# A change to a kernel

A Trainium2 kernel in raw Bass. Each change is traced through the code before it is run; then its result is given, and at the end why.

## The inputs

From the reference program:

~~~python
kernel_name = 'mk_dlrm_tower_d1_rec_r8_c971e3'
~~~

The reference program's inputs, by name, type and shape:

~~~text
dense_ctx: float32 [512, 16]
ids: int32 [512, 32]
tbl_0: float32 [12500, 32]
tbl_1: float32 [1000, 32]
tbl_2: float32 [1000, 32]
tbl_3: float32 [12500, 32]
tbl_4: float32 [125000, 32]
tbl_5: float32 [125000, 32]
tbl_6: float32 [125000, 32]
tbl_7: float32 [12500, 32]
tbl_8: float32 [1250, 32]
tbl_9: float32 [12500, 32]
tbl_10: float32 [12500, 32]
tbl_11: float32 [125000, 32]
tbl_12: float32 [125000, 32]
tbl_13: float32 [1250, 32]
tbl_14: float32 [12500, 32]
tbl_15: float32 [125000, 32]
tbl_16: float32 [12500, 32]
tbl_17: float32 [1250, 32]
tbl_18: float32 [1250, 32]
tbl_19: float32 [125000, 32]
tbl_20: float32 [1250, 32]
tbl_21: float32 [1250, 32]
tbl_22: float32 [1000, 32]
tbl_23: float32 [1250, 32]
tbl_24: float32 [1250, 32]
tbl_25: float32 [1250, 32]
tbl_26: float32 [1250, 32]
tbl_27: float32 [1000, 32]
tbl_28: float32 [1000, 32]
tbl_29: float32 [1000, 32]
tbl_30: float32 [1000, 32]
tbl_31: float32 [1000, 32]
W_top1: float32 [272, 512]
b_top1: float32 [512]
W_top2: float32 [512, 256]
b_top2: float32 [256]
W_top3: float32 [256, 1]
L0_rec_filter_0: float32 [1, 1024, 128]
L0_rec_filter_1: float32 [1, 4096, 128]
~~~

## The kernel

This version passes the check below. Lines that stand in the diff are not repeated here, as marked.

~~~python
from contextlib import ExitStack
import concourse.bass as bass
from concourse import mybir
F32 = mybir.dt.float32
F32R = mybir.dt.float32r
I32 = mybir.dt.int32
U32 = mybir.dt.uint32
ALU = mybir.AluOpType
ACT = mybir.ActivationFunctionType
AX = mybir.AxisListType
P = 128
FIELDS = 32
DIM = 32
MAPS = 128
GROUPS = 4
PER_GROUP = DIM // GROUPS
HALF = PER_GROUP // 2
COLS = HALF * P
HQ, HI = 8, 4
MQ, MJ = 16, 8
SHIFTS = 16
ST = 4
NJ = 3
CJ = MJ - NJ
# ... lines 25 to 33 stand in the diff
    B = ids.shape[0]
    TILES = B // P
    STRIPS = TILES * 2 * GROUPS
    CTX = dense_t.shape[0]
    N1, N2 = w_top1.shape[1], w_top2.shape[1]
    M1, M2 = N1 // P, N2 // P
    x_rows = nc.dram_tensor("x_rows", [STRIPS, 2 * FIELDS, COLS], F32).ap()
    cur0_rows = nc.dram_tensor("cur0_rows", [2, MAPS, COLS], F32).ap()
    with ExitStack() as ctx:
        def sb(name, shape, dt=F32):
            return ctx.enter_context(nc.sbuf_tensor(name, shape, dt))
        def psum(name, shape):
            return ctx.enter_context(nc.psum_tensor(name, shape, F32))
        def sem(name):
            return ctx.enter_context(nc.semaphore(name))
        ids_sb = sb("ids_sb", [P, TILES, FIELDS], I32)
        emb = sb("emb", [P, TILES * FIELDS * DIM])
        ident = sb("ident", [P, P])
        xt = sb("xt", [P, 2, COLS])
        w0 = sb("w0", [P, ST, MAPS])
        w0_far = sb("w0_far", [3 * FIELDS, MAPS], F32R)
        w1_sb = sb("w1_sb", [P, HI, NJ, MAPS])
        w1_hi = sb("w1_hi", [P, HI, CJ, MAPS], F32R)
        w1_lo = sb("w1_lo", [P, HI, CJ, MAPS], F32R)
        x_shift = sb("x_shift", [P, ST, COLS])
        x_four = sb("x_four", [P, COLS])
# ... lines 60 to 75 stand in the diff
        w0a, w0b = z[:, 0, :, 0:MAPS], z[:, 1, :, 0:MAPS]
        w0_far_raw = z[0:3 * FIELDS, 0, 0, MAPS:2 * MAPS]
        w1_raw = z_whole[:].rearrange("p r i c -> p (r i c)")[:, 0:HI * CJ * MAPS].rearrange(
            "p (i j n) -> p i j n", i=HI, n=MAPS)
        h1, h2, y_sb = z[:, 0, 0:M1, 0:B], z[:, 1, 0:M2, 0:B], z_whole[0:1, 0, 0, 0:B]
        pooled = emb[:, 0:2 * B].rearrange("p (l b) -> p l b", l=2)
        wt1 = emb[:, 2 * B:2 * B + 2 * N1].rearrange("p (k n) -> p k n", k=2)
# ... lines 83 to 89 stand in the diff
        ps_top = ps_rep
        ids_in = sem("ids_in")
        ident_in = sem("ident_in")
        w0_in = sem("w0_in")
        w1_in = sem("w1_in")
        w1_raw_in = sem("w1_raw_in")
        top_in = sem("top_in")
        gathered = [sem(f"gathered{t}") for t in range(TILES)]
        w_high = sem("w_high")
        w_ready = sem("w_ready")
        x_turned = sem("x_turned")
        x_copied = sem("x_copied")
        x_stored = [sem(f"x_stored{s}") for s in range(2)]
        shift_in = sem("shift_in")
        rep_in = [sem(f"rep_in{s}") for s in range(2)]
        cur0_rep_in = [sem(f"cur0_rep_in{s}") for s in range(2)]
        z_ready = sem("z_ready")
# ... lines 107 to 126 stand in the diff
        y_stored = sem("y_stored")
# ... lines 128 to 156 stand in the diff
            return z_index(STRIPS if isinstance(a, int) and a == STRIPS else 1, k) % RING
        block = ctx.enter_context(nc.Block())
        @block.gpsimd
        def _(pool):
            def gather(t):
                tile = emb[:, t * FIELDS * DIM:(t + 1) * FIELDS * DIM].rearrange("p (f d) -> p f d", d=DIM)
                for f in range(FIELDS):
                    nc.gpsimd.indirect_dma_start(
                        out=tile[:, f, :], out_offset=None, in_=tables[f],
# ... lines 166 to 226 stand in the diff
                s = half_tile % 2
                sp.wait_ge(x_copied, half_tile + 1)
                strips = x_rows[half_tile * GROUPS:(half_tile + 1) * GROUPS]
# ... lines 230 to 235 stand in the diff
                sp.wait_ge(cur0_stored, (a + 1) * DMA)
                rows = cur0_rows[s].rearrange("(q j) c -> q (j c)", j=MJ)
                sp.dma_start(
# ... lines 239 to 244 stand in the diff
                for a, src, step_h, step_s in ((w0a, w0_wide, 2 * FIELDS + 1, 1),
                                               (w0b, w0_tall, FIELDS + 1, FIELDS)):
                    sp.dma_start(
                        a[sq * FIELDS:(sq + 1) * FIELDS],
                        bass.AP(src.tensor, ST * sq * step_s * MAPS,
                                [[step_h * MAPS, FIELDS], [step_s * MAPS, ST], [1, MAPS]]),
                    ).then_inc(w0_in, DMA)
            sp.dma_start(w0_far_raw, bass.AP(w0_wide.tensor, SHIFTS * MAPS,
                                             [[0, 3], [(2 * FIELDS + 1) * MAPS, FIELDS], [1, MAPS]]),
                         ).then_inc(w0_in, DMA)
            w1_v = w1.rearrange("o (hq i mq jm) n -> (o hq) mq i (jm n)", hq=HQ, i=HI, mq=MQ)
            for hq in range(HQ):
                rows = slice(hq * MQ, (hq + 1) * MQ)
                sp.dma_start(w1_raw[rows].rearrange("p i j n -> p i (j n)"),
                             w1_v[hq, :, :, NJ * MAPS:]).then_inc(w1_raw_in, DMA)
# ... lines 260 to 271 stand in the diff
            sp.dma_start(wt1_ctx, w_top1[2 * P:2 * P + CTX]).then_inc(top_in, DMA)
            sp.dma_start(wt2, w_top2.rearrange("(k p) n -> p k n", p=P)).then_inc(top_in, DMA)
            with nc.allow_non_contiguous_dma(reason="a few hundred bias and column words"):
                sp.dma_start(wt3[:], w_top3.rearrange("(k p) o -> p (k o)", p=P)).then_inc(top_in, DMA)
# ... lines 276 to 284 stand in the diff
        @block.scalar
        def _(act):
            def copy_x(t):
                for s in range(2):
# ... lines 289 to 390 stand in the diff
                nc.scalar.activation(h1[:, m, :], ps_top[:, m % 2, 0:B], ACT.Relu,
                                     bias=bt1[:, m:m + 1]).then_inc(top_act, 1)
            for m in range(M2):
                act.wait_ge(top_sum, M1 + m + 1)
                nc.scalar.activation(h2[:, m, :], ps_top[:, m % 2, 0:B], ACT.Relu,
                                     bias=bt2[:, m:m + 1]).then_inc(top_act, 1)
            act.wait_ge(top_sum, M1 + M2 + 1)
            nc.scalar.copy(y_sb, ps_top[0:1, 0, 0:B]).then_inc(top_act, 1)
        @block.vector
# ... lines 400 to 454 stand in the diff
            nc.vector.tensor_tensor(w0[:], w0a, w0b, ALU.add).then_inc(w_ready, 1)
            dve.wait_ge(w_high, 1)
            low = slice(FIELDS, 2 * FIELDS)
            nc.vector.tensor_tensor(w0_far[low], w0_far_raw[low], w0_far[low],
                                    ALU.subtract).then_inc(w_ready, 1)
            dve.wait_ge(w_high, 2)
# ... lines 461 to 473 stand in the diff
                pe.wait_ge(gathered[t], FIELDS * DMA)
# ... lines 475 to 484 stand in the diff
                early = a if isinstance(a, int) else STRIPS
# ... lines 486 to 511 stand in the diff
                    last.then_inc(halves_used if halved else z_used, 1)
            def step(a, s):
                layer1(a, s)
                layer2(a - 1, 1 - s)
            pe.wait_ge(ident_in, DMA)
            turn_x(0)
            pe.wait_ge(w_ready, 4)
            layer1(0, 0)
            pe.wait_ge(w1_in, HQ * DMA)
            for a in range(1, TURN_STEP + TILES):
                if a > TURN_STEP:
                    turn_x(a - TURN_STEP)
                step(a, a % 2)
            with pe.Fori(3, STRIPS // 2 - 1) as k:
                step(2 * k + 1, 1)
                step(2 * k + 2, 0)
            step(STRIPS - 1, 1)
            layer2(STRIPS - 1, 1)
            pe.wait_ge(top_in, TOP_DMAS * DMA)
            pe.wait_ge(folded, 4 * TILES)
            for m in range(M1):
                cols = slice(m * P, (m + 1) * P)
                if m >= 2:
                    pe.wait_ge(top_act, m - 1)
                bank = ps_top[:, m % 2, 0:B]
                nc.tensor.matmul(bank, wt1[:, 0, cols], pooled[:, 0, :], start=True, stop=False)
                nc.tensor.matmul(bank, wt1[:, 1, cols], pooled[:, 1, :], start=False, stop=False)
                nc.tensor.matmul(bank, wt1_ctx[:, cols], ctx_sb, start=False, stop=True).then_inc(top_sum, 1)
            for m in range(M2):
                pe.wait_ge(top_act, M1)
                for k in range(M1):
                    last = nc.tensor.matmul(ps_top[:, m % 2, 0:B], wt2[:, k, m * P:(m + 1) * P], h1[:, k, :],
                                            start=(k == 0), stop=(k == M1 - 1))
                last.then_inc(top_sum, 1)
            pe.wait_ge(top_act, M1 + M2)
            for k in range(M2):
                last = nc.tensor.matmul(ps_top[0:1, 0, 0:B], wt3[:, k:k + 1], h2[:, k, :],
                                        start=(k == 0), stop=(k == M2 - 1))
            last.then_inc(top_sum, 1)
def kernel(**inputs):
    import numpy as np
    import concourse.bacc as bacc
    from concourse.bass_utils import run_bass_kernel_spmd
    nc = bacc.Bacc("TRN2", target_bir_lowering=False, num_devices=1)
    arrays = {}
    def dram_in(name, a):
        a = np.ascontiguousarray(a)
        arrays[name] = a
        return nc.dram_tensor(name, a.shape, mybir.dt.from_np(a.dtype), kind="ExternalInput").ap()
    filter_0 = np.asarray(inputs["L0_rec_filter_0"]).reshape(FIELDS, FIELDS, MAPS)
    dense_t = dram_in("dense_t", np.asarray(inputs["dense_ctx"]).T)
    ids = dram_in("ids_in", inputs["ids"])
    tables = [dram_in(f"tbl_{f}", inputs[f"tbl_{f}"]) for f in range(FIELDS)]
    top = [dram_in(n, inputs[n]) for n in ("W_top1", "b_top1", "W_top2", "b_top2", "W_top3")]
    w0_wide = dram_in("w0_wide", np.concatenate([filter_0, filter_0], axis=1))
    w0_tall = dram_in("w0_tall", np.concatenate([filter_0, filter_0], axis=0))
    w1 = dram_in("w1", inputs["L0_rec_filter_1"])
    identity = dram_in("identity", np.eye(P, dtype=np.float32))
    out = nc.dram_tensor("y", (inputs["ids"].shape[0], 1), F32, kind="ExternalOutput").ap()
    build_cin_tower(nc, dense_t, ids, tables, *top, w0_wide, w0_tall, w1, identity, out)
    r = run_bass_kernel_spmd(nc, [arrays], core_ids=[0])
    return r.results[0]["y"]
~~~

## The check

Each version is built for the chip and then run in the instruction-level simulator with its race detector on. The run must end, and the outputs must be finite and agree with the reference within bounds. A version can fail by a data race, a semaphore race, a deadlock, NaN or inf, wrong values, a read of memory that it has not written, or a refusal by the build. The simulator fills memory that was never written with NaN and refuses most reads of bytes that still belong to an earlier tile. The race detector takes semaphore waits and drains, with what follows from them, as order. Queue order serves between TensorE's matmuls and transposes, except in the row-tile case below; on another engine it does not order a compute instruction's write after an earlier compute instruction's read, whatever the distance. It also counts as data races, when nothing orders them, two engines on one PSUM bank and 32-partition quadrant, reads included; two matmuls from different row tiles of one tiling mode into one bank and quadrant; and two Pool instructions in which different Q7 cores both read or both write the same 16 partitions, the cores being counted from each operand's start partition. A wait on an engine's compute instruction covers its earlier compute instructions. Most reads of SBUF or PSUM bytes last written under another tensor's name are refused, padding included.

## Change 1, to the kernel above

~~~diff
--- before.py
+++ after.py
@@ -25,9 +25,10 @@
 NATIVE = NJ + 1
 ORDER = [(True, 0), (False, 0), (True, 1), (False, 1), (True, 2), (False, 2), (True, 3), (True, 4)]
 RING = 2
-BANKS = 2
-POOL_HALVES = 4
-POOL_FROM = 4
+DEEP = 3
+PASSES = 1 + MJ
+BANKS = 3
+POOL_FROM = 5
 DMA = 16
 def build_cin_tower(nc: bass.Bass, dense_t, ids, tables, w_top1, b_top1, w_top2, b_top2, w_top3,
                     w0_wide, w0_tall, w1, identity, out):
@@ -60,16 +61,14 @@
         x_far = sb("x_far", [3 * FIELDS, COLS])
         x_rep = sb("x_rep", [P, 2, HI, COLS])
         cur0 = sb("cur0", [P, 2, COLS])
-        cur1 = sb("cur1", [P, 2, COLS])
         cur0_rep = sb("cur0_rep", [P, 2, MJ, COLS])
         z = sb("z", [P, RING, HI, COLS])
-        z_whole = sb("z_whole", [P, RING, HI, COLS])
-        z_hi = sb("z_hi", [P, 2, HI, COLS], F32R)
-        z_lo = sb("z_lo", [P, 2, HI, COLS], F32R)
+        z_whole = sb("z_whole", [P, DEEP, HI, COLS])
+        z_hi = sb("z_hi", [P, DEEP, HI, COLS], F32R)
+        z_lo = sb("z_lo", [P, RING, HI, COLS], F32R)
         far_whole = sb("far_whole", [3 * FIELDS, COLS])
         far = sb("far", [3 * FIELDS, COLS], F32R)
         acc = sb("acc", [P, 2, COLS])
-        zero = sb("zero", [P, 1])
         wt3 = sb("wt3", [P, M2])
         bt1 = sb("bt1", [P, M1])
         bt2 = sb("bt2", [P, M2])
@@ -83,7 +82,7 @@
         wt2 = emb[:, 2 * B + 2 * N1:2 * B + 2 * N1 + M1 * N2].rearrange("p (k n) -> p k n", k=M1)
         at = 2 * B + 2 * N1 + M1 * N2
         wt1_ctx, ctx_sb = emb[0:CTX, at:at + N1], emb[0:CTX, at + N1:at + N1 + B]
-        ps_x = psum("ps_x", [P, 2, COLS])
+        ps_x = psum("ps_x", [P, COLS])
         ps0 = psum("ps0", [P, 2, COLS])
         ps1 = psum("ps1", [P, 2, COLS])
         ps_rep = psum("ps_rep", [P, BANKS, COLS])
@@ -107,20 +106,19 @@
         z_used = sem("z_used")
         whole_ready = sem("whole_ready")
         hi_ready = sem("hi_ready")
-        rep_ready = sem("rep_ready")
+        passed = sem("passed")
         lo_ready = sem("lo_ready")
         pool_lo_ready = sem("pool_lo_ready")
         halves_used = sem("halves_used")
         far_whole_ready = sem("far_whole_ready")
         far_hi_ready = sem("far_hi_ready")
         far_ready = sem("far_ready")
+        pool_far_ready = sem("pool_far_ready")
         l0_done = sem("l0_done")
         cur0_ready = sem("cur0_ready")
         cur0_stored = sem("cur0_stored")
-        cur1_ready = sem("cur1_ready")
         acc0_done = sem("acc0_done")
         acc1_done = sem("acc1_done")
-        zeroed = sem("zeroed")
         folded = sem("folded")
         top_sum = sem("top_sum")
         top_act = sem("top_act")
@@ -128,29 +126,49 @@
         W0_DMAS = 2 * SHIFTS // ST + 1
         TOP_DMAS = 7
         SHIFT_DMAS = 3
+        TAKE_PLACE = 3
         TURN_STEP = 3
-        assert NATIVE % RING == 0 and MJ % BANKS == 0
-        def halved_slot(s, k):
+        assert NATIVE % RING == 0 and PASSES % BANKS == 0
+        def is_number(a, below):
+            return isinstance(a, int) and a < below
+        def lo_slot(s, k):
             return (CJ * s + k) % RING
-        def by_pool(c, k):
-            return k < POOL_HALVES and not (isinstance(c, int) and c < POOL_FROM)
+        def last_in(c, k, buffers):
+            if k >= buffers:
+                return c, k - buffers
+            return c - 1, max(x for x in range(CJ) if x % buffers == k)
         def wait_halved(eng, c, k):
-            if by_pool(c, k):
-                eng.wait_ge(pool_lo_ready, POOL_HALVES * (c - POOL_FROM) + k + 1)
-            elif isinstance(c, int) and c < POOL_FROM:
+            if is_number(c + 1, POOL_FROM):
                 eng.wait_ge(lo_ready, CJ * c + k + 1)
             else:
-                eng.wait_ge(lo_ready, CJ * POOL_FROM + (CJ - POOL_HALVES) * (c - POOL_FROM) + k - POOL_HALVES + 1)
+                eng.wait_ge(pool_lo_ready, CJ * (c + 1 - POOL_FROM) + k + 1)
         def wait_product(eng, c, p):
             halved, k = ORDER[p]
             if halved:
                 eng.wait_ge(whole_ready, CJ * c + k + 1)
             else:
                 eng.wait_ge(z_ready, z_index(c + 1, k + 1) + 1)
+        def wait_taken(eng, a, place):
+            if place == 0:
+                eng.wait_ge(far_whole_ready, a + 1)
+            else:
+                wait_product(eng, a - 1, place - 1)
+        def pass_index(a, place):
+            if isinstance(a, int) and a == 0:
+                return 0
+            return PASSES * (a - 1) + 1 + place - (1 if isinstance(a, int) and a == STRIPS else 0)
+        def pass_bank(a, place):
+            return pass_index(a if isinstance(a, int) and a in (0, STRIPS) else 1, place) % BANKS
         def low_half(eng, c, sc, k, done):
-            slot = halved_slot(sc, k)
             eng.wait_ge(hi_ready, CJ * c + k + 1)
-            eng.tensor_tensor(z_lo[:, slot], z_whole[:, slot], z_hi[:, slot], ALU.subtract).then_inc(done, 1)
+            if not (isinstance(c, int) and CJ * c + k < RING):
+                eng.wait_ge(halves_used, CJ * c + k - RING + 1)
+            eng.tensor_tensor(z_lo[:, lo_slot(sc, k)], z_whole[:, k % DEEP], z_hi[:, k % DEEP],
+                              ALU.subtract).then_inc(done, 1)
+        def far_low_half(eng, a, done):
+            eng.wait_ge(far_hi_ready, a + 1)
+            low = slice(2 * FIELDS, 3 * FIELDS)
+            eng.tensor_tensor(far[low], far_whole[low], far[low], ALU.subtract).then_inc(done, 1)
         def z_index(a, k):
             return NATIVE * (a - 1) + 1 + k - (1 if isinstance(a, int) and a == STRIPS else 0)
         def z_slot(a, k):
@@ -166,61 +184,24 @@
                         in_offset=bass.IndirectOffsetOnAxis(
                             ap=ids_sb[:, t, f:f + 1].bitcast(U32), axis=0),
                     ).then_inc(gathered[t], DMA)
-            def add(layer, a, r):
-                cur, ready, done = ((cur0, cur0_ready, acc0_done), (cur1, cur1_ready, acc1_done))[layer]
-                pool.wait_ge(ready, a + 1)
-                if r == 0:
-                    nc.gpsimd.tensor_tensor(acc[:, layer, :], cur[:, 0, :], zero[:].to_broadcast([P, COLS]),
-                                            ALU.add).then_inc(done, 1)
-                else:
-                    pool.wait_ge(done, a)
-                    nc.gpsimd.tensor_tensor(acc[:, layer, :], acc[:, layer, :], cur[:, r % 2, :],
-                                            ALU.add).then_inc(done, 1)
-            def fold(layer, t):
-                done = (acc0_done, acc1_done)[layer]
-                pool.wait_ge(done, 2 * GROUPS * (t + 1))
-                nc.gpsimd.tensor_tensor(acc[:, layer, 0:2 * P], acc[:, layer, 0:2 * P],
-                                        acc[:, layer, 2 * P:4 * P], ALU.add).then_inc(folded, 1)
-                pool.wait_ge(folded, 4 * t + 2 * layer + 1)
-                nc.gpsimd.tensor_tensor(pooled[:, layer, bass.ds(t * P, P)], acc[:, layer, 0:P],
-                                        acc[:, layer, P:2 * P], ALU.add).then_inc(folded, 1)
-                pool.wait_ge(folded, 4 * t + 2 * layer + 2)
-            nc.gpsimd.memset(zero[:], 0.0).then_inc(zeroed, 1)
-            def low_halves(c, sc, ks):
-                for k in ks:
-                    low_half(nc.gpsimd, c, sc, k, pool_lo_ready)
-            def step(a, s, r, t=0):
-                low_halves(a - 1, 1 - s, range(1))
-                add(1, a - 2, (r - 2) % (2 * GROUPS))
-                if r < 2:
-                    fold(r, t - 1)
-                low_halves(a - 1, 1 - s, range(1, 2))
-                add(0, a, r)
-                low_halves(a - 1, 1 - s, range(2, POOL_HALVES))
+            def step(a, s):
+                if not is_number(a, POOL_FROM + 1):
+                    pool.wait_ge(pool_lo_ready, CJ * (a - POOL_FROM))
+                far_low_half(nc.gpsimd, a, pool_far_ready)
+                pool.wait_ge(pool_far_ready, a + 1 - POOL_FROM)
+                for k in range(CJ):
+                    low_half(nc.gpsimd, a - 1, 1 - s, k, pool_lo_ready)
             pool.wait_ge(ids_in, DMA)
-            gather(0)
-            gather(1)
-            pool.wait_ge(zeroed, 1)
-            add(0, 0, 0)
-            add(0, 1, 1)
-            gather(2)
-            gather(3)
-            for a in range(2, 2 * GROUPS):
-                if a > POOL_FROM:
-                    step(a, a % 2, a)
-                else:
-                    add(1, a - 2, a - 2)
-                    add(0, a, a)
-            pool.wait_ge(x_turned, 2 * TILES)
-            with pool.Fori(1, TILES) as t:
-                for r in range(2 * GROUPS):
-                    step(2 * GROUPS * t + r, r % 2, r, t)
-            low_halves(STRIPS - 1, 1, range(1))
-            add(1, STRIPS - 2, 2 * GROUPS - 2)
-            fold(0, TILES - 1)
-            low_halves(STRIPS - 1, 1, range(1, POOL_HALVES))
-            add(1, STRIPS - 1, 2 * GROUPS - 1)
-            fold(1, TILES - 1)
+            for t in range(TILES):
+                gather(t)
+            for t in range(TILES):
+                pool.wait_ge(gathered[t], FIELDS * DMA)
+            step(POOL_FROM, POOL_FROM % 2)
+            with pool.Fori((POOL_FROM + 1) // 2, STRIPS // 2) as k:
+                step(2 * k, 0)
+                step(2 * k + 1, 1)
+            for k in range(CJ):
+                low_half(nc.gpsimd, STRIPS - 1, 1, k, pool_lo_ready)
         @block.sync
         def _(sp):
             def store_x(half_tile):
@@ -230,6 +211,31 @@
                 for twice in range(2):
                     sp.dma_start(strips[:, twice * FIELDS:(twice + 1) * FIELDS, :].rearrange("g f c -> f g c"),
                                  xt[:, s, :]).then_inc(x_stored[s], DMA)
+            def wait_x(a):
+                if isinstance(a, int) and a < 2 * GROUPS:
+                    sp.wait_ge(x_stored[a // GROUPS], 2 * DMA)
+                else:
+                    for s in range(2):
+                        sp.wait_ge(x_stored[s], TILES * 2 * DMA)
+            def load_shift(a):
+                wait_x(a)
+                first = x_rows[bass.ds(a, 1), 0:1, :].rearrange("o f c -> (o f) c")
+                sp.dma_start(x_shift[:].rearrange("p t c -> p (t c)"),
+                             bass.AP(first.tensor, first.offset,
+                                     [[ST * COLS, SHIFTS // ST], [COLS, FIELDS], [1, ST * COLS]]),
+                             ).then_inc(shift_in, DMA)
+                sp.dma_start(x_four[:], bass.AP(first.tensor, first.offset,
+                                                [[0, SHIFTS // ST], [COLS, FIELDS], [1, COLS]]),
+                             ).then_inc(shift_in, DMA)
+                sp.dma_start(x_far[:], bass.AP(first.tensor, first.offset + SHIFTS * COLS,
+                                               [[0, 3], [COLS, FIELDS], [1, COLS]]),
+                             ).then_inc(shift_in, DMA)
+            def load_rep(a, s):
+                wait_x(a)
+                first = x_rows[bass.ds(a, 1), 0:1, :].rearrange("o f c -> (o f) c")
+                sp.dma_start(x_rep[:, s].rearrange("p i c -> p (i c)"),
+                             bass.AP(first.tensor, first.offset,
+                                     [[HI * COLS, HQ], [0, MQ], [1, HI * COLS]])).then_inc(rep_in[s], DMA)
             def copy_cur0(a, s):
                 sp.wait_ge(cur0_ready, a + 1)
                 sp.dma_start(cur0_rows[s], cur0[:, s, :]).then_inc(cur0_stored, DMA)
@@ -239,6 +245,14 @@
                     cur0_rep[:, s].rearrange("p j c -> p (j c)"),
                     rows.unsqueeze(0).to_broadcast([HQ, MQ, MJ * COLS]),
                 ).then_inc(cur0_rep_in[s], DMA)
+            def step(a, s):
+                if not (isinstance(a, int) and a == STRIPS - 1):
+                    sp.wait_ge(far_whole_ready, a + 1)
+                    load_shift(a + 1)
+                if not is_number(a, 2):
+                    wait_product(sp, a - 2, MJ - 1)
+                load_rep(a, s)
+                copy_cur0(a, s)
             sp.dma_start(ids_sb[:], ids.rearrange("(t p) f -> p t f", p=P)).then_inc(ids_in, DMA)
             sp.dma_start(ident[:], identity).then_inc(ident_in, DMA)
             for sq in range(SHIFTS // ST):
@@ -260,12 +274,13 @@
                 sp.dma_start(w1_sb[rows].rearrange("p i j n -> p i (j n)"),
                              w1_v[hq, :, :, 0:NJ * MAPS]).then_inc(w1_in, DMA)
             store_x(0)
+            load_shift(0)
             store_x(1)
             for a in range(TURN_STEP + TILES):
                 if a > TURN_STEP:
                     store_x(2 * (a - TURN_STEP))
                     store_x(2 * (a - TURN_STEP) + 1)
-                copy_cur0(a, a % 2)
+                step(a, a % 2)
             sp.wait_ge(x_turned, 2 * TILES)
             sp.dma_start(ctx_sb, dense_t).then_inc(top_in, DMA)
             sp.dma_start(wt1, w_top1[0:2 * P].rearrange("(k p) n -> p k n", p=P)).then_inc(top_in, DMA)
@@ -276,9 +291,9 @@
                 sp.dma_start(bt1[:], b_top1.rearrange("(k p) -> p k", p=P)).then_inc(top_in, DMA)
                 sp.dma_start(bt2[:], b_top2.rearrange("(k p) -> p k", p=P)).then_inc(top_in, DMA)
             with sp.Fori(3, STRIPS // 2 - 1) as k:
-                copy_cur0(2 * k + 1, 1)
-                copy_cur0(2 * k + 2, 0)
-            copy_cur0(STRIPS - 1, 1)
+                step(2 * k + 1, 1)
+                step(2 * k + 2, 0)
+            step(STRIPS - 1, 1)
             sp.wait_ge(top_act, M1 + M2 + 1)
             sp.dma_start(out.rearrange("b o -> o b"), y_sb).then_inc(y_stored, DMA)
             sp.wait_ge(y_stored, DMA)
@@ -289,102 +304,81 @@
                     act.wait_ge(x_turned, 2 * t + s + 1)
                     if t > 0:
                         act.wait_ge(x_stored[s], t * 2 * DMA)
-                    nc.scalar.copy(xt[:, s, :], ps_x[:, s, :]).then_inc(x_copied, 1)
-            def load_shift(a):
-                first = x_rows[bass.ds(a, 1), 0:1, :].rearrange("o f c -> (o f) c")
-                act.dma_start(x_shift[:].rearrange("p t c -> p (t c)"),
-                              bass.AP(first.tensor, first.offset,
-                                      [[ST * COLS, SHIFTS // ST], [COLS, FIELDS], [1, ST * COLS]]),
-                              ).then_inc(shift_in, DMA)
-                act.dma_start(x_four[:], bass.AP(first.tensor, first.offset,
-                                                 [[0, SHIFTS // ST], [COLS, FIELDS], [1, COLS]]),
-                              ).then_inc(shift_in, DMA)
-                act.dma_start(x_far[:], bass.AP(first.tensor, first.offset + SHIFTS * COLS,
-                                                [[0, 3], [COLS, FIELDS], [1, COLS]]),
-                              ).then_inc(shift_in, DMA)
-            def load_rep(a, s):
-                first = x_rows[bass.ds(a, 1), 0:1, :].rearrange("o f c -> (o f) c")
-                act.dma_start(x_rep[:, s].rearrange("p i c -> p (i c)"),
-                              bass.AP(first.tensor, first.offset,
-                                      [[HI * COLS, HQ], [0, MQ], [1, HI * COLS]])).then_inc(rep_in[s], DMA)
-            def high_half(c, sc, k):
-                g, slot = CJ * c + k, halved_slot(sc, k)
-                act.wait_ge(whole_ready, g + 1)
-                if not isinstance(g, int) or g >= RING:
-                    act.wait_ge(halves_used, g - RING + 1)
-                nc.scalar.copy(z_hi[:, slot], z_whole[:, slot]).then_inc(hi_ready, 1)
-            def pass_rep(c, sc, turn, p):
-                if p == 0:
-                    act.wait_ge(cur0_rep_in[sc], (turn + 1) * DMA)
-                if p >= BANKS:
-                    wait_product(act, c, p - BANKS)
-                elif not isinstance(c, int) or c > 0:
-                    wait_product(act, c - 1, p - BANKS + MJ)
-                halved, k = ORDER[p]
-                j = NJ + k if halved else k
-                nc.scalar.copy(ps_rep[:, p % BANKS, :], cur0_rep[:, sc, j, :]).then_inc(rep_ready, 1)
-            def take_cur1(c, s):
-                act.wait_ge(halves_used, CJ * (c + 1))
-                if not isinstance(c, int) or c >= 2:
-                    act.wait_ge(acc1_done, c - 1)
-                nc.scalar.activation(cur1[:, s, :], ps1[:, s, :], ACT.Relu).then_inc(cur1_ready, 1)
+                    nc.scalar.copy(xt[:, s, :], ps_x[:]).then_inc(x_copied, 1)
+            def pass_factor(a, s, turn, place):
+                bank = pass_bank(a, place)
+                if not (isinstance(a, int) and pass_index(a, place) < BANKS):
+                    back = place - BANKS
+                    if isinstance(a, int) and a in (1, STRIPS):
+                        full = [(x, y) for x in (a - 1, a) for y in range(PASSES)
+                                if not (x == 0 and y > 0) and not (x == STRIPS and y == 0)]
+                        wait_taken(act, *full[full.index((a, place)) - BANKS])
+                    elif back >= 0:
+                        wait_taken(act, a, back)
+                    else:
+                        wait_taken(act, a - 1, back + PASSES)
+                if place == 0:
+                    act.wait_ge(shift_in, (a + 1) * SHIFT_DMAS * DMA)
+                    factor = x_four[:]
+                else:
+                    sc, turn_c = 1 - s, turn if s == 1 else turn - 1
+                    if place == 1:
+                        act.wait_ge(cur0_rep_in[sc], (turn_c + 1) * DMA)
+                    halved, k = ORDER[place - 1]
+                    factor = cur0_rep[:, sc, NJ + k if halved else k, :]
+                nc.scalar.copy(ps_rep[:, bank, :], factor).then_inc(passed, 1)
+            def high_half(c, k):
+                act.wait_ge(whole_ready, CJ * c + k + 1)
+                before, kb = last_in(c, k, DEEP)
+                if not (isinstance(before, int) and before < 0):
+                    act.wait_ge(halves_used, CJ * before + kb + 1)
+                nc.scalar.copy(z_hi[:, k % DEEP], z_whole[:, k % DEEP]).then_inc(hi_ready, 1)
             def take_cur0(a, s):
                 act.wait_ge(l0_done, a + 1)
-                if not isinstance(a, int) or a >= 2:
+                if not is_number(a, 2):
                     act.wait_ge(cur0_stored, (a - 1) * DMA)
-                    act.wait_ge(acc0_done, a - 1)
                 nc.scalar.activation(cur0[:, s, :], ps0[:, s, :], ACT.Relu).then_inc(cur0_ready, 1)
             def step(a, s, turn):
-                early = a if isinstance(a, int) else TURN_STEP + TILES
-                c, sc, turn_c = a - 1, 1 - s, turn if s == 1 else turn - 1
-                if early < STRIPS:
-                    act.wait_ge(far_whole_ready, a + 1)
-                    if early < STRIPS - 1:
-                        load_shift(a + 1)
-                    if early > 0:
+                last = isinstance(a, int) and a == STRIPS
+                for place in range(1 if last else 0, PASSES):
+                    if place == 0:
+                        act.wait_ge(far_whole_ready, a + 1)
                         act.wait_ge(l0_done, a)
-                    nc.scalar.copy(far[:], far_whole[:]).then_inc(far_hi_ready, 1)
-                    if early >= 2:
-                        wait_product(act, a - 2, MJ - 1)
-                    load_rep(a, s)
-                if early == 0:
-                    take_cur0(a, s)
-                    for p in range(BANKS):
-                        pass_rep(a, s, turn, p)
-                else:
-                    for p in range(MJ):
-                        if p + BANKS < MJ:
-                            pass_rep(c, sc, turn_c, p + BANKS)
-                        elif early < STRIPS:
-                            pass_rep(a, s, turn, p + BANKS - MJ)
-                        halved, k = ORDER[p]
+                        nc.scalar.copy(far[:], far_whole[:]).then_inc(far_hi_ready, 1)
+                    else:
+                        halved, k = ORDER[place - 1]
                         if halved:
-                            high_half(c, sc, k)
-                        if p == 0 and early >= 2:
-                            take_cur1(a - 2, s)
-                        if p == 2 and early < STRIPS:
-                            take_cur0(a, s)
+                            high_half(a - 1, k)
+                    if place + BANKS < PASSES:
+                        pass_factor(a, s, turn, place + BANKS)
+                    elif isinstance(a, int) and a == STRIPS - 1:
+                        pass_factor(a + 1, 1 - s, turn + s, place + BANKS - PASSES + 1) \
+                            if place + BANKS - PASSES + 1 < BANKS + 1 else None
+                    elif not last:
+                        pass_factor(a + 1, 1 - s, turn + s, place + BANKS - PASSES)
+                    if place == TAKE_PLACE and not last:
+                        take_cur0(a, s)
             act.wait_ge(w0_in, W0_DMAS * DMA)
             nc.scalar.copy(w0_far[:], w0_far_raw).then_inc(w_high, 1)
             act.wait_ge(w1_raw_in, HQ * DMA)
             nc.scalar.copy(w1_hi[:], w1_raw).then_inc(w_high, 1)
             copy_x(0)
-            act.wait_ge(x_stored[0], 2 * DMA)
-            load_shift(0)
-            for a in range(TURN_STEP + TILES):
+            pass_factor(0, 0, 0, 0)
+            act.wait_ge(far_whole_ready, 1)
+            nc.scalar.copy(far[:], far_whole[:]).then_inc(far_hi_ready, 1)
+            pass_factor(1, 1, 0, 0)
+            take_cur0(0, 0)
+            for place in range(1, BANKS):
+                pass_factor(1, 1, 0, place)
+            for a in range(1, TURN_STEP + TILES):
                 if a > TURN_STEP:
                     copy_x(a - TURN_STEP)
-                if a == TURN_STEP:
-                    act.wait_ge(x_stored[1], 2 * DMA)
                 step(a, a % 2, a // 2)
-            for s in range(2):
-                act.wait_ge(x_stored[s], TILES * 2 * DMA)
             with act.Fori(3, STRIPS // 2 - 1) as k:
                 step(2 * k + 1, 1, k)
                 step(2 * k + 2, 0, k + 1)
             step(STRIPS - 1, 1, STRIPS // 2 - 1)
             step(STRIPS, 0, STRIPS // 2)
-            take_cur1(STRIPS - 1, 1)
             act.wait_ge(top_in, TOP_DMAS * DMA)
             for m in range(M1):
                 act.wait_ge(top_sum, m + 1)
@@ -400,55 +394,84 @@
         def _(dve):
             def layer1_products(a, first=False):
                 dve.wait_ge(shift_in, (a + 1) * SHIFT_DMAS * DMA)
+                dve.wait_ge(passed, pass_index(a, 0) + 1)
+                four = ps_rep[:, pass_bank(a, 0)]
                 slot = 0 if first else z_slot(a, 0)
                 if not first and not (isinstance(a, int) and z_index(a, 0) < RING):
                     dve.wait_ge(z_used, z_index(a, 0) - RING + 1)
                 nc.vector.tensor_tensor(
-                    z[:, slot], x_shift[:], x_four[:].unsqueeze(1).to_broadcast([P, ST, COLS]),
+                    z[:, slot], x_shift[:], four.unsqueeze(1).to_broadcast([P, ST, COLS]),
                     ALU.mult).then_inc(z_ready, 1)
                 if not first:
-                    dve.wait_ge(far_ready, a)
-                nc.vector.tensor_tensor(far_whole[:], x_four[0:3 * FIELDS], x_far[:],
+                    if is_number(a - 1, POOL_FROM):
+                        dve.wait_ge(far_ready, a)
+                    else:
+                        dve.wait_ge(pool_far_ready, a - POOL_FROM)
+                nc.vector.tensor_tensor(far_whole[:], x_far[:], four[0:3 * FIELDS],
                                         ALU.mult).then_inc(far_whole_ready, 1)
-            def far_low_half(a):
-                dve.wait_ge(far_hi_ready, a + 1)
-                low = slice(2 * FIELDS, 3 * FIELDS)
-                nc.vector.tensor_tensor(far[low], far_whole[low], far[low], ALU.subtract).then_inc(far_ready, 1)
-            def product(into, c, sc, p, j):
-                dve.wait_ge(rep_ready, MJ * c + p + 1)
+            def product(into, a, s, p, j):
+                dve.wait_ge(passed, pass_index(a, p + 1) + 1)
                 return nc.vector.tensor_tensor(
-                    into, x_rep[:, sc], ps_rep[:, p % BANKS].unsqueeze(1).to_broadcast([P, HI, COLS]), ALU.mult)
-            def step(a, s, turn, last=False):
-                early = a if isinstance(a, int) else STRIPS
+                    into, x_rep[:, 1 - s],
+                    ps_rep[:, pass_bank(a, p + 1)].unsqueeze(1).to_broadcast([P, HI, COLS]), ALU.mult)
+            def add(layer, a, r):
+                done = (acc0_done, acc1_done)[layer]
+                if layer == 0:
+                    dve.wait_ge(cur0_ready, a + 1)
+                else:
+                    dve.wait_ge(halves_used, CJ * (a + 1))
+                bank = (ps0, ps1)[layer][:, r % 2, :]
+                if r == 0:
+                    nc.vector.tensor_scalar(acc[:, layer, :], bank, 0.0, None, ALU.max).then_inc(done, 1)
+                else:
+                    dve.wait_ge(done, a)
+                    nc.vector.scalar_tensor_tensor(out=acc[:, layer, :], in0=bank, scalar=0.0,
+                                                   in1=acc[:, layer, :], op0=ALU.max,
+                                                   op1=ALU.add).then_inc(done, 1)
+            def fold(layer, t):
+                done = (acc0_done, acc1_done)[layer]
+                dve.wait_ge(done, 2 * GROUPS * (t + 1))
+                nc.vector.tensor_tensor(acc[:, layer, 0:2 * P], acc[:, layer, 0:2 * P],
+                                        acc[:, layer, 2 * P:4 * P], ALU.add).then_inc(folded, 1)
+                dve.wait_ge(folded, 4 * t + 2 * layer + 1)
+                nc.vector.tensor_tensor(pooled[:, layer, bass.ds(t * P, P)], acc[:, layer, 0:P],
+                                        acc[:, layer, P:2 * P], ALU.add).then_inc(folded, 1)
+                dve.wait_ge(folded, 4 * t + 2 * layer + 2)
+            def step(a, r, turn, t):
+                s = r % 2
+                last = isinstance(a, int) and a == STRIPS
                 if not last:
                     layer1_products(a)
                 c, sc = a - 1, 1 - s
                 owed = None
-                if early >= 2:
-                    owed = (a - 2, s, CJ - 1)
-                turn_c = turn if s == 1 else turn - 1
-                dve.wait_ge(rep_in[sc], (turn_c + 1) * DMA)
+                dve.wait_ge(rep_in[sc], ((turn if s == 1 else turn - 1) + 1) * DMA)
                 for p, (halved, k) in enumerate(ORDER):
+                    if p == 3:
+                        if not is_number(a, 2):
+                            add(1, a - 2, (r - 2) % (2 * GROUPS))
+                        if r < 2 and not is_number(a, 2):
+                            fold(r, t - 1)
                     if not halved:
                         idx = z_index(a, k + 1)
                         if not isinstance(a, int) or idx >= RING:
                             dve.wait_ge(z_used, idx - RING + 1)
-                        product(z[:, z_slot(a, k + 1)], c, sc, p, k).then_inc(z_ready, 1)
+                        product(z[:, z_slot(a, k + 1)], a, s, p, k).then_inc(z_ready, 1)
+                    else:
+                        before, kb = last_in(c, k, DEEP)
+                        if not (isinstance(before, int) and before < 0):
+                            wait_halved(dve, before, kb)
+                        product(z_whole[:, k % DEEP], a, s, p, NJ + k).then_inc(whole_ready, 1)
                     if owed is not None:
-                        low_half(nc.vector, *owed, lo_ready)
+                        low_half(nc.vector, c, sc, owed, lo_ready)
                         owed = None
-                    if halved:
-                        if k >= RING:
-                            wait_halved(dve, c, k - RING)
-                        elif early >= 2:
-                            wait_halved(dve, c - 1, k - RING + CJ)
-                        product(z_whole[:, halved_slot(sc, k)], c, sc, p, NJ + k).then_inc(whole_ready, 1)
-                        if not by_pool(c, k) and k < CJ - 1:
-                            owed = (c, sc, k)
-                    if p == 1 and not last:
-                        far_low_half(a)
-                if last:
-                    low_half(nc.vector, c, sc, CJ - 1, lo_ready)
+                    if halved and is_number(a, POOL_FROM):
+                        owed = k
+                    if p == 1 and is_number(a, POOL_FROM):
+                        far_low_half(nc.vector, a, far_ready)
+                    if p == 4 and not last:
+                        add(0, a, r)
+                if owed is not None:
+                    low_half(nc.vector, c, sc, owed, lo_ready)
             dve.wait_ge(w0_in, W0_DMAS * DMA)
             nc.vector.memset(w0b[0:FIELDS, 0, :], 0.0).then_inc(w_ready, 1)
             dve.wait_ge(w_ready, 1)
@@ -461,13 +484,17 @@
             nc.vector.tensor_tensor(w1_lo[:], w1_raw, w1_hi[:], ALU.subtract).then_inc(w_ready, 1)
             dve.wait_ge(w_ready, 4)
             layer1_products(0, first=True)
-            far_low_half(0)
-            for a in range(1, POOL_FROM + 2):
-                step(a, a % 2, a // 2)
-            with dve.Fori(POOL_FROM // 2 + 1, STRIPS // 2) as k:
-                step(2 * k, 0, k)
-                step(2 * k + 1, 1, k)
-            step(STRIPS, 0, STRIPS // 2, last=True)
+            far_low_half(nc.vector, 0, far_ready)
+            add(0, 0, 0)
+            for a in range(1, 2 * GROUPS):
+                step(a, a, a // 2, 0)
+            dve.wait_ge(x_turned, 2 * TILES)
+            with dve.Fori(1, TILES) as t:
+                for r in range(2 * GROUPS):
+                    step(2 * GROUPS * t + r, r, GROUPS * t + r // 2, t)
+            step(STRIPS, 0, STRIPS // 2, TILES)
+            add(1, STRIPS - 1, 2 * GROUPS - 1)
+            fold(1, TILES - 1)
         @block.tensor
         def _(pe):
             def turn_x(t):
@@ -475,10 +502,10 @@
                 src = emb[:, t * FIELDS * DIM:(t + 1) * FIELDS * DIM].rearrange(
                     "p (fg e) -> p e fg", e=PER_GROUP)
                 for half in range(2):
-                    if t > 0:
-                        pe.wait_ge(x_copied, 2 * t + half - 1)
+                    if 2 * t + half > 0:
+                        pe.wait_ge(x_copied, 2 * t + half)
                     for e in range(HALF):
-                        last = nc.tensor.transpose(ps_x[:, half, e * P:(e + 1) * P],
+                        last = nc.tensor.transpose(ps_x[:, e * P:(e + 1) * P],
                                                    src[:, half * HALF + e], ident[:])
                     last.then_inc(x_turned, 1)
             def layer1(a, s):
@@ -486,26 +513,29 @@
                 slot = 0 if early == 0 else z_slot(a, 0)
                 pe.wait_ge(z_ready, z_index(a, 0) + 1 if early else 1)
                 if early >= 2:
-                    pe.wait_ge(cur0_ready, a - 1)
+                    pe.wait_ge(acc0_done, a - 1)
                 for t in range(ST):
                     last = nc.tensor.matmul(ps0[:, s, :], w0[:, t, :], z[:, slot, t, :], start=(t == 0),
                                             stop=False)
                 last.then_inc(z_used, 1)
-                pe.wait_ge(far_ready, a + 1)
+                if is_number(a, POOL_FROM):
+                    pe.wait_ge(far_ready, a + 1)
+                else:
+                    pe.wait_ge(pool_far_ready, a + 1 - POOL_FROM)
                 nc.tensor.matmul(ps0[:, s, :], w0_far[:], far[:], start=False,
                                  stop=True).then_inc(l0_done, 1)
             def layer2(c, s):
                 if not isinstance(c, int) or c >= 2:
-                    pe.wait_ge(cur1_ready, c - 1)
+                    pe.wait_ge(acc1_done, c - 1)
                 for p, (halved, k) in enumerate(ORDER):
                     if not halved:
                         pe.wait_ge(z_ready, z_index(c + 1, k + 1) + 1)
                         runs = [(w1_sb[:, i, k, :], z[:, z_slot(c + 1, k + 1), i, :]) for i in range(HI)]
                     else:
                         wait_halved(pe, c, k)
-                        slot = halved_slot(s, k)
-                        runs = [(w[:, i, k, :], half[:, slot, i, :]) for i in range(HI)
-                                for w, half in ((w1_lo, z_hi), (w1_hi, z_hi), (w1_hi, z_lo))]
+                        hi, lo = z_hi[:, k % DEEP], z_lo[:, lo_slot(s, k)]
+                        runs = [(w[:, i, k, :], half[:, i, :]) for i in range(HI)
+                                for w, half in ((w1_lo, hi), (w1_hi, hi), (w1_hi, lo))]
                     for n, (weights, moving) in enumerate(runs):
                         last = nc.tensor.matmul(ps1[:, s, :], weights, moving, start=(p == 0 and n == 0),
                                                 stop=(p == MJ - 1 and n == len(runs) - 1))
~~~

### Trace

1. Hunks, in order.
- Constants: DEEP=3, PASSES=9, BANKS 2→3, POOL_FROM 4→5.
- Buffers: `cur1` and `zero` go. `z_whole` and `z_hi` get 3 slots, `z_lo` has RING=2, `ps_x` shrinks to one bank, `ps_rep` grows to three.
- Semaphores: `passed` and `pool_far_ready` are added; `rep_ready`, `cur1_ready` and `zeroed` go.
- Helpers: `last_in`, `pass_index`, `pass_bank`, `wait_taken`, `far_low_half`.
- Pool: all gathers first, then far and low halves from step 5 on; the adds leave.
- SP: takes over `load_shift` and `load_rep`.
- ACT: `pass_factor` also copies `x_four` into PSUM; `take_cur1` is gone.
- DVE: reads `four` from PSUM, and does the adds from ps0/ps1 and the folds.
- PE: new waits on `acc0_done`, `acc1_done`, `x_copied` and `pool_far_ready`.

2. Space, with TILES=4 (the old code gathers tiles 0 to 3). PSUM: 1+2+2+3 = 8 banks. SBUF: ids 512, emb 16384, ident 512, xt 4096, w0 2048, w0_far 512, w1 tensors 26624, x_shift 8192, x_four and x_far 4096, x_rep 16384, cur0 4096, cur0_rep 32768, z 16384, z_whole and z_hi 49152, z_lo 16384, far pair 4096, acc 4096. This totals 206336, plus small biases. The usable space is about 208 KiB, so it fits.

3. Pass numbering. (0,0) is 0, (1,0) is 1, (2,0) is 10, (31,8) is 279, (32,1) is 280. ACT issues 0, 1, then (1,1), (1,2). Step 1 issues places 3..8, then (2,0..2). At a=31, places 6..8 give (32,1..3), and step 32 gives 4..8. The order is gapless. Banks: 9%3=0, so index 1 stands for every middle strip; STRIPS is handled with its own index.

4. Is a `ps_rep` bank overwritten while DVE reads it? Index 3, (1,2), takes `full[0]`=(0,0), hence far_whole_ready≥1, which covers both DVE reads of that bank. (2,0) waits on (1,6), index 7=10−3. (32,1) waits on (31,6), 277=280−3. Each DVE read waits for `passed`. Both engines stay off one bank at one time.

5. `x_four`, `x_shift`, `x_far`: `load_shift(a+1)` waits `far_whole_ready, a + 1`. That DVE instruction follows the z product and waited for the ACT copy of `x_four`, so all three readers are finished. It also follows shift_in≥48(a+1), so loads of two strips do not mix on `shift_in`.

6. `x_rep`: `wait_product(sp, a - 2, MJ - 1)` names p=7, the last reader of that slot. DVE at a=32 wants rep_in[1]≥16·16, and slot 1 gets strips 1,3,..,31, sixteen loads.

7. `x_stored`: the first wait on [1] is for load_shift(4) in SP step 3, before store_x(2) and (3) in step 4, so 32 can only mean the first pair. From strip 8 on, both wait for 128, all issued by a=6.

8. `cur0_rep` slot s: readers are ACT passes (a−1,1..8), all issued before `take_cur0(a)`, whose `cur0_ready` SP awaits. `cur0` itself is guarded by `cur0_stored`. Losing the `acc0_done` wait there is harmless, as adds now read ps0.

9. Halves. `last_in` for k=0,1,2 gives (c−1,3),(c−1,4),(c−1,2); k=3,4 give (c,0),(c,1). DVE waits on that low half before writing `z_whole`; ACT waits halves_used≥5·before+kb+1 before writing `z_hi`, and PE's use there followed the low half's read. `z_lo` uses parity of 5c+k with halves_used≥g−1. Same-engine write-after-read on DVE is closed by `wait_halved`, not by queue order.

10. Handover. DVE does low halves for c≤3 (20 counts) and far halves for strips 0..4 (5 counts). Pool step(5) does far 5 and lows of c=4. `wait_halved` with c=4 asks pool_lo_ready≥k+1; `layer1_products(6)` asks pool_far_ready≥1. Both match. The tail covers c=31.

11. Do Pool cores overlap? Far operands start at partition 64, lows at 0. `pool_lo_ready, CJ * (a - POOL_FROM)` before and `pool_far_ready` after serialise the two kinds, satisfying the Trainium skill's warning that consecutive Pool instructions are no barrier between cores.

12. Adds. `add(0,a)` waits cur0_ready a+1, so ACT's read of that ps0 bank has ended; PE's layer1(a+2) waits acc0_done≥a+1. `add(1,a)` waits halves_used≥5(a+1), and the last product in ORDER is halved, so the sum is complete; layer2(a+2) waits acc1_done≥a+1. Each add has one PSUM and at most one SBUF tensor, legal on VectorE.

13. Folds. At a=8t, p=3, `fold(0,t-1)` sees acc0_done=8t, before add(0,8t) at p=4 restarts the sum. fold(1,t-1) comes at 8t+1, before add(1,8t) at 8t+2. Folded counts run 4t+1..4t+4; the end gives 16. `pooled` lies in emb, and `dve.wait_ge(x_turned, 2 * TILES)` precedes it.

14. Deadlock, start: ACT pass (1,0) needs load_shift(1), which needs far_whole 0, which needs pass 0 only. take_cur0(0) needs layer1(0), whose far half DVE issues before its add. cur0_rep(0) follows. turn_x half 1 waits x_copied≥1, and copy_x(0) delivers it.

15. Deadlock, middle step a. DVE p=3 blocks on layer2(a−2), which needs the high half (a−2,4) from ACT step a−1; that needs only pass (a,1) and cur0_rep(a−1), whose take came at place 3. DVE p=4 blocks on take_cur0(a); ACT reaches it having needed only p=2, and PE's layer1(a) needs the far half, reached at p=1 or by Pool after lows of a−2. DVE p=5 wants (a,1) used, needing low (a−1,0), also free. At a=4, turn_x(1), copy_x(1) and store_x(2) need only step-3 work. No cycle.

16. `far`: ACT's copy waits l0_done≥a; `far_whole` is rewritten after the previous low half. The tail's h1, h2, y_sb and ps_top follow PE's wait on folded and all halves.

17. Weighing: the riskiest new access is DVE reading ps0/ps1 beside ACT and PE; `cur0_ready`, `halves_used`, `acc0_done` and `acc1_done` close it. No fault was found, so the forecast is a pass. The remaining doubt is in left-out lines and long wait chains.

Verdict before the run: it passes the check (chance of passing: 84 in 100).

### Result

The version passed the check.

## Why change 1 passed

A near version failed with a data race:

~~~text
RaceCondition: Serialization hazard (Pool instruction with Q7 core 0 reading SBUF partitions 64-79 then Pool instruction with Q7 core 4 reading SBUF partitions 64-79): the earlier instruction is Pool instruction #134 and engine Pool is only synchronized with Pool instructions through #4 when the current instruction issues; two Q7 cores both reading, or both writing, the same 16 SBUF partitions at the same time can corrupt data and hang the Pool engine (seen on trn2 hardware). Make the Pool engine wait for the earlier instruction's completion before it issues the current one.
Earlier instruction:
[cut]
~~~

From that version to this one:

~~~diff
--- before.py
+++ after.py
@@ -186,5 +186,8 @@
                     ).then_inc(gathered[t], DMA)
             def step(a, s):
+                if not is_number(a, POOL_FROM + 1):
+                    pool.wait_ge(pool_lo_ready, CJ * (a - POOL_FROM))
                 far_low_half(nc.gpsimd, a, pool_far_ready)
+                pool.wait_ge(pool_far_ready, a + 1 - POOL_FROM)
                 for k in range(CJ):
                     low_half(nc.gpsimd, a - 1, 1 - s, k, pool_lo_ready)
~~~

The easiest place to break is Pool's `step`, which now runs two kinds of subtraction back to back. `far_low_half` works on `low = slice(2 * FIELDS, 3 * FIELDS)`, partitions 64 to 95, so its cores count from partition 64 and core 0 reads 64-79. `low_half` works on all 128 partitions, where core 4 reads 64-79.

The near version issued both with no wait between them on the far half's completion. Its message names exactly these cores: core 0 earlier, then core 4. The pair is likely `far_low_half` and the first `low_half`. That low half waits for `hi_ready`, which ACT raises for k=0 before `take_cur0`, so it does not imply that the far half has finished.

`pool.wait_ge(pool_far_ready, a + 1 - POOL_FROM)` closes this: at a=5 it asks 1. `pool.wait_ge(pool_lo_ready, CJ * (a - POOL_FROM))` closes the reverse order: at a=6 it asks 5, the whole of step 5. The two waits were not run separately.

The rule, from the message, is that two Pool instructions may not have different cores both reading, or both writing, the same 16 partitions unless the first is waited for. The Trainium skill's GPSIMD page supports its basis: consecutive Pool instructions are no barrier between cores.

On a chip. No chip run of this version is shown, and a pass in the simulator leaves that open.

The trace in hindsight. The forecast was right. Step 11 decided the point that the near version failed on, naming the start partitions 64 and 0 and both waits. Recounted: 206336 bytes against about 208 KiB; pass indices 277, 279 and 280; 20 low halves and 5 far halves on DVE before the handover; `folded` ending at 16. Step 17 ranks the ps0/ps1 reads as riskiest, while the near version failed at the Pool pair; step 11 had already closed that pair. The pass settles, for the simulator, the doubt about "left-out lines and long wait chains".

To carry over. When Pool takes on instructions whose operands start at different partitions, map the cores from each operand's start, and check for a wait on the earlier instruction's completion in both orders, loop wrap included.
